# A change to a kernel

A Trainium2 kernel in raw Bass. Each change is traced through the code before it is run; then its result is given, and at the end why.

## The inputs

The reference program's inputs, by name, type and shape:

~~~text
x: float32 [4096, 256]
adj: float32 [4096, 4096]
L0_gnn_W: float32 [4, 64, 64]
L0_gnn_V: float32 [4, 2, 64, 1]
L0_gnn_enc_bn_gamma: float32 [256]
L0_gnn_enc_bn_beta: float32 [256]
L0_gnn_enc_mlp_W: float32 [256, 256]
L0_gnn_enc_mlp_b: float32 [256]
L0_gnn_enc_mlp_bn_gamma: float32 [256]
L0_gnn_enc_mlp_bn_beta: float32 [256]
L0_gnn_dec_mlp_W: float32 [256, 256]
L0_gnn_dec_mlp_b: float32 [256]
L0_gnn_dec_mlp_bn_gamma: float32 [256]
L0_gnn_dec_mlp_bn_beta: float32 [256]
~~~

## The kernel

This version passes the check below. Parts that the changes do not touch are left out, as marked.

~~~python
from contextlib import ExitStack
import concourse.bass as bass
from concourse import mybir
ALU = mybir.AluOpType
ACT = mybir.ActivationFunctionType
F32 = mybir.dt.float32
F16 = mybir.dt.float16
F8 = mybir.dt.float8e4
ds = bass.ds
P = 128
N = 4096
F = 256
H = 4
D = F // H
NT = N // P
NB = F // P
HP = 2
CH = 2048
NCH = N // CH
BK = 512
# ... lines 21 to 35 stand in the diff
def build(nc, xT, x, adjT, W, WT, V, enc_g, enc_b, encm_WT, encm_bias, encm_g, encm_b,
# ... lines 37 to 43 stand in the diff
        def sb(name, shape, dt=F32):
            return ctx.enter_context(nc.sbuf_tensor(name, shape, dt))
        def sem(name):
            return ctx.enter_context(nc.semaphore(name))
        vals = sb("vals", [P, NT, F])
        agg = sb("agg", [P, NB, N])
        ering = sb("ering", [P, RING, HP * CH])
# ... lines 51 to 56 stand in the diff
        vbd = sb("vbd", [P, NB, 2 * H])
        wenc = sb("wenc", [P, NB, F])
        wdec = sb("wdec", [P, NB, F])
        cols = sb("cols", [P, NB, 8])
        f2h = sb("f2h", [P, NT, H])
        dsm = sb("dsm", [P, 32])
        rsm = sb("rsm", [P, 32])
        ident = sb("ident", [P, P])
        ones16 = sb("ones16", [P, 2], F16)
        eps = sb("eps", [P, 2])
        stats = sb("stats", [P, NB, NC, 6])
        mv = sb("mv", [P, NB, 2])
        bnc = sb("bnc", [P, 3, NB, 4])
        lnst = sb("lnst", [P, NT, 6])
        lnmv = sb("lnmv", [P, NT, 2])
        lnsd = sb("lnsd", [P, NT, 2])
        degs = sb("degs", [P, GT, 8])
        ps = ctx.enter_context(nc.psum_tensor("ps", [P, 8, BK], F32))
        mask_w = io[:, 0:RING * CH // 4].rearrange("p (s n) -> p s n", s=RING)
        mask = io[:, 0:RING * CH // 4].bitcast(F8).rearrange("p (s n) -> p s n", s=RING)
        stage = io[:, 2048:6144].rearrange("p (s n) -> p s n", s=2)
        rden = io[:, 6144:8192]
        adjg_w = io[:, :].rearrange("p (s t n) -> p s t n", s=2, t=NT)
# ... lines 80 to 86 stand in the diff
        tmp_dec = f1b[:, :, :, :].rearrange("p a h (k n) -> p a (h k) n", n=BK)
        yc = ering[:, 0:2, :]
        xn = ering[:, 2:4, :].rearrange("p a (t f) -> p (a t) f", f=F)
        x1s = ering[:, 0:2, :].bitcast(F16).rearrange("p a (t c) -> p (a t) c", c=2 * F)
        dtmp = f1b[:, 0, :, :].rearrange("p h (k f) -> p (h k) f", f=F)
        utmp = f1b[:, 1, :, :].rearrange("p h (k f) -> p (h k) f", f=F)
        ybuf = agg[:, 0, :].rearrange("p (k f) -> p k f", f=F)
        s = {k: sem(k) for k in (
            "zeroed", "w_in", "mlp_in", "cols_in", "ident_set", "ones_set",
# ... lines 96 to 108 stand in the diff
        stage_in = [sem(f"stage_in{k}") for k in range(2)]
        adj_stored = [sem(f"adj_stored{k}") for k in range(RING)]
        adjg_in = [sem(f"adjg_in{k}") for k in range(2)]
        out_free = [sem(f"out_free{k}") for k in range(GT)]
        def first_visit(p):
            return p in (0, NB)
        def visit(p):
            return sum(first_visit(q) for q in range(p))
        def reload(p):
            return p - visit(p)
        def chunk(p):
            return (p % PASSES) // NB
# ... lines 121 to 147 stand in the diff
        @block.sync
        def _(sp):
            sp.wait_ge(s["zeroed"], 3)
            with nc.allow_non_contiguous_dma(reason="single columns of the small V"):
                for h in range(H):
                    rows, b, c = slice(D * (h % 2), D * (h % 2) + D), h // 2, D * (h % 2)
                    sp.dma_start(wtbd[rows, b, c:c + D], WT[h]).then_inc(s["w_in"], 16)
                    sp.dma_start(vbd[rows, b, h:h + 1], V[h, 0]).then_inc(s["w_in"], 16)
                    sp.dma_start(vbd[rows, b, H + h:H + h + 1], V[h, 1]).then_inc(s["w_in"], 16)
                    sp.dma_start(wm[rows, b, c:c + D], W[h]).then_inc(s["w_in"], 16)
# ... lines 158 to 164 left out
            def store_f1(c):
                sp.wait_ge(s["f1_copied"], (c + 1) * NC // NCH)
                sp.dma_start(f1_d[:, c * CH:(c + 1) * CH], f1row[:, c * CH:(c + 1) * CH])\
                    .then_inc(s["f1_stored"], 16)
                sp.wait_ge(s["f1_stored"], 16 * (c + 1))
            def load_f1(p):
                for h in range(HP):
                    src = f1_d[pair(p) * HP + h:pair(p) * HP + h + 1, chunk(p) * CH:(chunk(p) + 1) * CH]
                    sp.dma_start(f1b[:, p % 2, h, :], src.to_broadcast([P, CH])).then_inc(f1_in[p % 2], 16)
# ... lines 174 to 223 stand in the diff
                    sp.dma_start(den_d[pair(p) * HP + h:pair(p) * HP + h + 1, chunk(p) * CH:(chunk(p) + 1) * CH],
                                 rden[D * h:D * h + 1, :]).then_inc(s["den_stored"], 16)
                sp.wait_ge(s["den_stored"], 32 * (p + 1))
                for h in range(HP):
                    src = den_d[pair(p) * HP + h, chunk(p) * CH:(chunk(p) + 1) * CH]
                    sp.dma_start(dsm[D * h:D * h + D, :], src.rearrange("(q c) -> q c", c=32))\
# ... lines 230 to 238 left out
            def load_rec(p):
                for h in range(HP):
                    src = rec_d[pair(p) * HP + h:pair(p) * HP + h + 1, chunk(p) * CH:(chunk(p) + 1) * CH]
                    sp.dma_start(rden[D * h:D * h + D, :], src.to_broadcast([D, CH])).then_inc(s["rden_in"], 16)
            for p in range(2 * PASSES):
# ... lines 244 to 270 stand in the diff
            sp.wait_ge(s["e_used"], halves(2 * PASSES * NT))
            sp.dma_start(xn, x.rearrange("(t p) f -> p t f", p=P)).then_inc(s["xn_in"], 16)
            sp.wait_ge(s["agg_done"], 2 * PASSES)
            adj_v = adj8.rearrange("(t p) n -> p t n", p=P)
            def load_group(g, slot):
                sp.dma_start(adjg_w[:, slot, :, :], adj_v[:, :, ds(g * (GI // 4), GI // 4)]).then_inc(adjg_in[slot], 16)
            def store_group(g):
                for k in range(GT):
                    sp.wait_ge(s["y_ready"], GT * g + k + 1)
                    sp.dma_start(out[ds(g * GI + k * P, P), :], ybuf[:, k, :]).then_inc(out_free[k], 16)
            load_group(0, 0)
            load_group(1, 1)
            with sp.Fori(0, NG // 2 - 1) as gg:
                for v in range(2):
                    sp.wait_ge(s["u_full"], GT * (2 * gg + v + 1))
# ... lines 286 to 292 left out
        def _(pool):
# ... lines 294 to 299 left out
                               base=0, pattern=[[-1, P]], channel_multiplier=1).then_inc(s["ident_set"], 1)
            pool.memset(vx[:, :, :, :], 1.0).then_inc(s["ones_set"], 1)
            pool.memset(ones16[:, :], 1.0).then_inc(s["ones_set"], 1)
            pool.memset(eps[:, 0:1], EPS_BN).then_inc(s["ones_set"], 1)
# ... lines 304 to 321 stand in the diff
                        held(pool)
                        for h in range(HP):
                            pool.tensor_tensor(vd[:, h * D:(h + 1) * D], v[:, h * D:(h + 1) * D], his[h],
# ... lines 325 to 335 stand in the diff
                if p == PASSES:
                    pool.wait_ge(s["e_used"], halves(NT * PASSES))
                    pool.memset(vx[:, :, :, :], 0.0).then_inc(s["vx_zero"], 1)
                    pool.wait_ge(s["vx_zero"], 1)
                    pool.wait_ge(s["tr_copied"], NT // 2)
                steps(p, 0)
                with pool.Fori(1, ITS) as it:
                    steps(p, it)
# ... lines 344 to 379 stand in the diff
                act.activation(tmp[:, 0, slot + v, :], ps[:, bank + v, :], ACT.Exp, bias=b)
                act.activation(tmp[:, 1, slot + v, :], ps[:, bank + v, :], ACT.Relu, bias=b).then_inc(s[free], 1)
            def bn_sqrt(k):
                act.wait_ge(s["bn_mv"], k + 1)
                act.activation(bnc[:, k, :, 0], mv[:, :, 1], ACT.Sqrt, bias=eps[:, 0:1]).then_inc(s["bn_sd"], 1)
            def encoder():
# ... lines 386 to 394 left out
                with act.Fori(0, 2) as i:
                    for v in range(NC):
                        act.wait_ge(s["tr_full"], NC * i + v + 1)
# ... lines 398 to 426 left out
            def hi(g):
# ... lines 428 to 430 left out
            def lo(g):
                act.wait_ge(s["d_made"], g + 1)
                act.activation(x1s[:, 8 * g:8 * g + 8, F:2 * F], dtmp[:, 8 * (g % 2):8 * (g % 2) + 8, :],
                               ACT.Copy, scale=SCALE).then_inc(s["lo_made"], 1)
# ... lines 435 to 445 stand in the diff
            bn_sqrt(2)
            act.wait_ge(s["bn_step"], 4 * 3)
            for c in range(4):
                affine_out(c)
# ... lines 450 to 465 left out
            with act.Fori(0, NG) as g:
                for k in range(GT):
                    act.wait_ge(s["u_full"], GT * g + k + 1)
                    act.activation(utmp[:, k, :], ps[:, k, F:2 * F], ACT.Copy, scale=1.0 / SCALE)\
                        .then_inc(s["lo_scaled"], 1)
                    act.activation(degs[:, k, 0:1], ps[:, 4 + k, 0:1], ACT.Sqrt).then_inc(s["deg_sqrt"], 1)
                    act.wait_ge(s["y_step"], 3 * (GT * g + k) + 3)
# ... lines 473 to 475 left out
        def _(dve):
            dve.wait_ge(s["wv_done"], 1)
            dve.tensor_copy(wm[:, :, P:P + 2 * H],
                            ps[:, 0, 0:NB * 2 * H].rearrange("p (b c) -> p b c", b=NB)).then_inc(s["wv_copied"], 1)
            def f1_rows(c):
                for u in range(4):
                    dve.wait_ge(s["f1_full"], 4 * c + u + 1)
# ... lines 483 to 491 stand in the diff
                    for b in range(NB):
                        last = dve.tensor_scalar(f2h[:, ds(n, 1), b * HP:(b + 1) * HP],
                                                 bank[:, b:b + 1, P + H + b * HP:P + H + (b + 1) * HP],
# ... lines 495 to 554 stand in the diff
                    a = agg[rows, pair(p), chunk(p) * CH:(chunk(p) + 1) * CH].rearrange("p (k n) -> p k n", k=4)
                    banks = slice(4 * h, 4 * h + 4)
                    if p < PASSES:
                        dve.tensor_copy(a, ps[0:D, banks, :]).then_inc(s["evacuated"], 1)
                        dve.tensor_copy(rden[D * h:D * h + 1, :].rearrange("p (k n) -> p k n", k=4),
                                        ps[D:D + 1, banks, :]).then_inc(s["evacuated"], 1)
                    else:
                        k = HP * (p - PASSES) + h + 1
                        dve.tensor_scalar(a, ps[D * (1 - h):D * (1 - h) + D, banks, :], 1.0 / SCALE, None, ALU.mult)\
                            .then_inc(s["u_step"], 1)
                        dve.wait_ge(s["u_step"], k)
                        dve.tensor_tensor(a, ps[rows, banks, :], a, ALU.add).then_inc(s["evacuated"], 1)
            def reciprocals(p):
                dve.wait_ge(s["den_in"], 32 * (p + 1))
                dve.tensor_scalar(dsm[:, :], dsm[:, :], TINY, None, ALU.max).then_inc(s["rec_made"], 1)
                dve.wait_ge(s["rec_made"], 2 * p + 1)
                dve.reciprocal(rsm[:, :], dsm[:, :]).then_inc(s["rec_made"], 1)
            def normalise(p):
                dve.wait_ge(s["rden_in"], 32 * (p + 1))
                dve.wait_ge(s["evacuated"], evacuations(p))
                a = agg[:, pair(p), chunk(p) * CH:(chunk(p) + 1) * CH]
                if p < PASSES:
                    dve.tensor_tensor(a, a, rden[:, :], ALU.mult).then_inc(s["agg_done"], 1)
                    dve.wait_ge(s["agg_done"], p + 1)
                    for k in range(4):
                        c = chunk(p) * 4 + k
                        last = dve.bn_stats(stats[:, pair(p), c, :], agg[:, pair(p), c * BK:(c + 1) * BK])
                    return last
                dve.scalar_tensor_tensor(out=a, in0=a, scalar=1.0 / SCALE, in1=rden[:, :], op0=ALU.mult,
                                         op1=ALU.mult).then_inc(s["agg_done"], 1)
# ... lines 585 to 589 left out
            def bn_coefficients(k, gamma, beta):
                for b in range(NB):
                    last = dve.bn_aggr(mv[:, b, :], stats[:, b, :, :].rearrange("p c s -> p (c s)"))
                last.then_inc(s["bn_mv"], 1)
# ... lines 594 to 600 left out
            def h_piece(base, c, v, tmp, src, dst):
                for o in range(NB):
                    k, slot = base + 2 * c + o, 2 * v + o
# ... lines 604 to 613 left out
                    dve.bn_stats(stats[:, o, ds(c, 1), :], dst[:, o, cc]).then_inc(s["h_ready"], 1)
            def yc_piece(c, v):
                for o in range(NB):
                    k, slot = 2 * c + o, 4 + 2 * v + o
# ... lines 618 to 622 left out
                    dve.tensor_scalar(yc[:, o, ds(c * BK, BK)], r, -1.0, None, ALU.add).then_inc(s["yc_ready"], 1)
            def encoder():
                bn_coefficients(0, 0, 1)
                for cc in (slice(0, BK), slice(BK, N)):
                    for b in range(NB):
                        dve.tensor_scalar(agg[:, b, cc], agg[:, b, cc], bnc[:, 0, b, 1:2], bnc[:, 0, b, 3:4],
                                          ALU.mult, ALU.add).then_inc(s["xn_ready"], 1)
# ... lines 630 to 633 left out
                dve.wait_ge(s["h_ready"], 2 * NC)
                bn_coefficients(1, 3, 4)
                for c in range(NC):
                    for b in range(NB):
                        a = agg[:, b, c * BK:(c + 1) * BK]
                        dve.tensor_scalar(a, a, bnc[:, 1, b, 1:2], bnc[:, 1, b, 3:4], ALU.mult, ALU.add)\
                            .then_inc(s["em_ready"], 1)
            for p in range(2 * PASSES):
                if p == PASSES:
# ... lines 643 to 667 stand in the diff
            yc_piece(0, 0)
            with dve.Fori(0, NC // 2 - 1) as i:
                for v in range(2):
                    yc_piece(2 * i + v + 1, (v + 1) % 2)
                    h_piece(2 * NC, 2 * i + v, v, tmp_dec, yc, agg)
# ... lines 673 to 675 left out
            dve.wait_ge(s["h_ready"], 4 * NC)
            bn_coefficients(2, 6, 7)
            def sums(g):
                def tile_stats(j):
                    dve.wait_ge(s["sum_ready"], j + 1)
                    for t in range(2 * j, 2 * j + 2):
                        last = dve.bn_stats(lnst[:, t, :], vals[:, t, :])
                    return last
                for j in range(4 * g, 4 * g + 4):
                    dve.wait_ge(s["tr_full"], NT // 2 + j + 1)
# ... lines 686 to 693 left out
            def norm(g):
# ... lines 695 to 699 left out
                for t in range(8 * g, 8 * g + 8):
                    dve.tensor_scalar(vals[:, t, :], vals[:, t, :], lnmv[:, t, 0:1], lnsd[:, t, 1:2],
                                      ALU.subtract, ALU.mult).then_inc(s["x1_done"], 1)
            def rest(g):
# ... lines 704 to 707 left out
                dve.tensor_tensor(dtmp[:, 8 * (g % 2):8 * (g % 2) + 8, :], vals[:, t8, :], x1s[:, t8, 0:F],
                                  ALU.subtract).then_inc(s["d_made"], 1)
# ... lines 710 to 725 left out
            with dve.Fori(0, NG) as g:
                for k in range(GT):
# ... lines 728 to 756 left out
                    dve.reciprocal(lnsd[:, k, 1:2], degs[:, k, 7:8]).then_inc(s["fin_step"], 1)
                    dve.wait_ge(s["fin_step"], r + 1)
                    dve.wait_ge(out_free[k], 16 * g + 16)
                    dve.tensor_scalar(ybuf[:, k, :], utmp[:, k, :], lnmv[:, k, 0:1], lnsd[:, k, 1:2],
                                      ALU.subtract, ALU.mult).then_inc(s["y_ready"], 1)
        @block.tensor
        def _(pe):
            pe.wait_ge(s["w_in"], 16 * 4 * H)
            for b in range(NB):
                last = pe.matmul(ps[:, 0, b * 2 * H:(b + 1) * 2 * H], wtbd[:, b, :], vbd[:, b, :],
                                 start=True, stop=True)
            last.then_inc(s["wv_done"], 1)
            pe.wait_ge(s["wv_copied"], 1)
            def f1_rows(c):
                if c >= 4:
                    pe.wait_ge(s["f1_copied"], c - 3)
                if c % 2 == 0:
                    pe.wait_ge(x_in[c // 2], 16)
                for b in range(NB):
                    last = pe.matmul(ps[0:H, c % 4, :], wm[:, b, P:P + H], xTs[:, b, c * BK:(c + 1) * BK],
                                     start=(b == 0), stop=(b == NB - 1))
                last.then_inc(s["f1_full"], 1)
            for c in range(4):
                f1_rows(c)
            for n in range(NT):
                if n >= RING:
                    pe.wait_ge(s["xw_free"], n - RING + 1)
                if n % 8 == 0:
                    pe.wait_ge(x_in[n // 8], 16)
                for b in range(NB):
                    last = pe.matmul(ps[:, 4 + n % RING, b * (P + 2 * H):(b + 1) * (P + 2 * H)],
                                     xTs[:, b, n * P:(n + 1) * P], wm[:, b, :], start=True, stop=True)
                last.then_inc(s["xw_full"], 1)
            for c in range(4, NC):
                f1_rows(c)
# ... lines 792 to 828 stand in the diff
                    k = base + 2 * c + o
                    if k >= 4:
                        pe.wait_ge(s["z_free"], k - 3)
                    for b in range(NB):
                        last = pe.matmul(ps[:, k % 4, :], w[:, b, o * P:(o + 1) * P],
                                         src[:, b, c * BK:(c + 1) * BK], start=(b == 0), stop=(b == NB - 1))
                    last.then_inc(s["z_full"], 1)
            def transposes(c, bank):
                for q in range(2):
                    for t in range(2):
                        for b in range(NB):
                            n = 4 * c + 2 * q + t
                            last = pe.transpose(ps[:, bank + q, t * F + b * P:t * F + (b + 1) * P],
                                                agg[:, b, n * P:(n + 1) * P], ident[:, :])
                    last.then_inc(s["tr_full"], 1)
            for p in range(2 * PASSES):
                if p == PASSES:
                    pe.wait_ge(s["mlp_in"], 32)
                    pe.wait_ge(s["ident_set"], 2)
                    pe.wait_ge(s["evacuated"], evacuations(p - 1))
# ... lines 849 to 851 left out
                    pe.wait_ge(s["z_free"], 2 * NC)
# ... lines 853 to 857 left out
                    pe.wait_ge(s["tr_copied"], 2 * NC)
# ... lines 859 to 862 left out
            def y_chunk(c):
                pe.wait_ge(s["agg_done"], 2 * PASSES if c >= NC // NCH else 2 * PASSES - NB)
# ... lines 865 to 885 left out
            with pe.Fori(0, NG // 2) as gg:
                for v in range(2):
                    g = 2 * gg + v
                    pe.wait_ge(adjg_in[v], 16 * (gg + 1))
                    for k in range(GT):
                        pe.wait_ge(s["u_free"], GT * g + k + 1)
                        held(pe)
                        for t in range(NT):
# ... lines 894 to 897 left out
                            last = pe.matmul(ps[:, k, :], w, x1s[:, t, :], start=(t == 0), stop=(t == NT - 1))
# ... lines 899 to 924 left out
~~~

## The check

Each version is built for the chip and then run in the instruction-level simulator with its race detector on. The run must end, and the outputs must be finite and agree with the reference within bounds. A version can fail by a data race, a semaphore race, a deadlock, NaN or inf, wrong values, a read of memory that it has not written, or a refusal by the build. The simulator fills memory that was never written with NaN and refuses most reads of bytes that still belong to an earlier tile.

## Change 1, to the kernel above

~~~diff
--- before.py
+++ after.py
@@ -21,15 +21,17 @@
 NC = N // BK
 PASSES = NCH * NB
 RING = 4
-ITS = NT // RING
+CYCLE = 8
+ITS = NT // CYCLE
 EPS_BN = 1e-6
 EPS_LN = 1e-5
 EPS_NORM = 1e-12
 TINY = 1e-30
 SCALE = 2048.0
-STORED = 3
-SPLIT = 1
-MADE = RING - 1
+KEPT = [0, 3, 6]
+SPLIT = [2, 5]
+MADE = [u for u in range(CYCLE) if u not in KEPT]
+ALL = list(range(CYCLE))
 GI = 512
 NG = N // GI
 GT = GI // P
@@ -37,7 +39,7 @@
           decm_WT, decm_bias, decm_g, decm_b, out):
     adj8 = nc.dram_tensor("adj8", [N, N // 4], F32, kind="Internal").ap()
     f1_d = nc.dram_tensor("f1_d", [H, N], F32, kind="Internal").ap()
-    e_d = nc.dram_tensor("e_d", [PASSES * ITS * P, 2 * HP * CH], F16, kind="Internal").ap()
+    e_d = nc.dram_tensor("e_d", [PASSES * ITS * len(KEPT) * P, 2 * HP * CH], F16, kind="Internal").ap()
     den_d = nc.dram_tensor("den_d", [H, N], F32, kind="Internal").ap()
     rec_d = nc.dram_tensor("rec_d", [H, N], F32, kind="Internal").ap()
     with ExitStack() as ctx:
@@ -51,6 +53,7 @@
         f1b = sb("f1b", [P, 2, HP, CH])
         io = sb("io", [P, 8192])
         vx = sb("vx", [P, RING, HP, P])
+        vx16 = sb("vx16", [P, RING, 2 * P], F16)
         vd = sb("vd", [P, P])
         wm = sb("wm", [P, NB, P + 2 * H])
         wtbd = sb("wtbd", [P, NB, P])
@@ -80,7 +83,6 @@
         adjg = io[:, :].bitcast(F8).rearrange("p (s t n) -> p s t n", s=2, t=NT)
         ering16 = ering[:, :, :].bitcast(F16)
         split16 = io[:, 2048:6144].bitcast(F16)
-        vx16 = vx[:, :, :, :].rearrange("p s h m -> p s (h m)").bitcast(F16)
         xTs = ering[:, 2:4, :]
         f1row = agg[0:H, 0, :]
         tmp_enc = io[:, 2048:6144].rearrange("p (a k n) -> p a k n", a=2, n=BK)
@@ -96,13 +98,13 @@
             "wv_done", "wv_copied", "xw_full", "xw_free", "f1_full", "f1_copied", "f1_stored",
             "tanh_done", "e_ready", "p_ready", "e_used", "vx_ready", "mask_conv",
             "evacuated", "den_stored", "den_in", "rec_made", "rec_stored", "rden_in", "agg_done",
-            "stats_done", "split_step", "e_split", "e_stored", "split_done", "vx_zero", "v_step",
+            "stats_done", "split_step", "hi_split", "lo_split", "hi_stored", "lo_stored", "split_done", "vx_zero", "v_step",
             "em_ready", "u_step", "bn_mv", "bn_sd", "bn_step", "xn_ready", "z_full", "z_free", "elu_step", "y_step0",
             "h_ready", "y_full", "y_free", "yc_ready", "tr_full", "tr_copied", "emb_ready",
             "xn_in", "sum_ready", "ln_aggr", "ln_sd", "ln_rec", "x1_done", "hi_made",
             "d_made", "lo_made", "u_full", "u_free", "lo_scaled", "deg_step", "deg_sqrt", "y_step",
             "y_sqrt", "y_ready", "fin_step", "held")}
-        e_loaded = sem("e_loaded")
+        e_loaded = [sem(f"e_loaded{k}") for k in range(RING)]
         x_in = [sem(f"x_in{k}") for k in range(4)]
         f1_in = [sem(f"f1_in{b}") for b in range(2)]
         mask_in = [sem(f"mask_in{k}") for k in range(RING)]
@@ -121,27 +123,46 @@
         def pair(p):
             return p % NB
         def tile_of(it, u):
-            return it * RING + u
+            return it * CYCLE + u
+        def first_it(it):
+            return isinstance(it, int) and it == 0
+        def very_first(p, it, u):
+            return p == 0 and first_it(it) and u < RING
+        def computed(p):
+            return ALL if p < PASSES else MADE
+        def in_slot(p, u):
+            return [v for v in computed(p) if v % RING == u % RING]
         def made(p, it, u):
             if p < PASSES:
                 return NT * p + tile_of(it, u) + 1
-            return NT * PASSES + MADE * (ITS * (p - PASSES) + it) + u + 1
-        def made_before(p, it, u):
-            if p == PASSES and isinstance(it, int) and it == 0:
-                return NT * p - RING + u + 1
-            return made(p, it, u) - (RING if p < PASSES else MADE)
+            return NT * PASSES + len(MADE) * (ITS * (p - PASSES) + it) + MADE.index(u) + 1
+        def kept(p, it, u):
+            return len(KEPT) * (ITS * (p % PASSES) + it) + KEPT.index(u) + 1
+        def splits(p, it, u):
+            return len(SPLIT) * (ITS * (p - PASSES) + it) + SPLIT.index(u) + 1
+        def loads(p, it, u):
+            if p < PASSES:
+                return reload(p) * NT // RING + it * CYCLE // RING + u // RING + 1
+            us = in_slot(p, u)
+            return reload(PASSES) * NT // RING + len(us) * (ITS * (p - PASSES) + it) + us.index(u) + 1
+        def loaded(p, it, u):
+            us = [v for v in KEPT if v % RING == u % RING]
+            return len(us) * (ITS * (p - PASSES) + it) + us.index(u) + 1
+        def before(p, it, u, us=None):
+            mine = us(p, u) if us else [u % RING, u % RING + RING]
+            if mine.index(u):
+                return p, it, mine[mine.index(u) - 1]
+            if first_it(it):
+                return p - 1, ITS - 1, (us(p - 1, u) if us else mine)[-1]
+            return p, it - 1, mine[-1]
         def halves(tiles, h=HP - 1):
             return HP * (tiles - 1) + h + 1
-        def computed(p, u):
-            return p < PASSES or u != STORED
         def hi_lo(p):
             if p < PASSES - 1:
                 return agg[:, 0, CH:N].bitcast(F16), agg[:, 1, CH:N].bitcast(F16)
             return stage[:, 0, :].bitcast(F16), stage[:, 1, :].bitcast(F16)
         def evacuations(p):
             return 4 * (p + 1) if p < PASSES else 4 * PASSES + 2 * (p + 1 - PASSES)
-        def very_first(p, it):
-            return p == 0 and isinstance(it, int) and it == 0
         def held(eng):
             eng.sem_inc(s["held"], 1)
         block = ctx.enter_context(nc.Block())
@@ -174,50 +195,53 @@
             store_f1(0)
             load_f1(0)
             load_f1(1)
-            def bring_adj(p, it):
-                for u in range(RING):
+            def bring_adj(p, it, us=ALL):
+                for u in us:
                     n = tile_of(it, u)
                     k = visit(p) * NT + n
-                    if not (very_first(p, it) and u < 2):
+                    if not (very_first(p, it, u) and u < 2):
                         sp.wait_ge(s["mask_conv"], k - 1)
                     sp.dma_start(stage[:, u % 2, :], adjT[ds(n * P, P), chunk(p) * CH:(chunk(p) + 1) * CH])\
                         .then_inc(stage_in[u % 2], 16)
                     if u > 0:
-                        store_adj8(p, n - 1, u - 1)
-                    if u == 1:
-                        store_e_before(p, it)
-                store_adj8(p, tile_of(it, RING - 1), RING - 1)
-            def store_adj8(p, n, slot):
+                        store_adj8(p, it, u - 1)
+                    if u - 2 in KEPT:
+                        store_e(p, it, u - 2)
+                    if u == CYCLE - 1:
+                        store_adj8(p, it, u)
+                        if u - 1 in KEPT:
+                            store_e(p, it, u - 1)
+            def store_adj8(p, it, u):
+                n = tile_of(it, u)
                 sp.wait_ge(s["mask_conv"], visit(p) * NT + n + 1)
-                sp.dma_start(adj8[ds(n * P, P), chunk(p) * CH // 4:(chunk(p) + 1) * CH // 4], mask_w[:, slot, :])\
-                    .then_inc(adj_stored[slot], 16)
-            def load_masks(p, it):
-                for u in range(RING):
-                    if computed(p, u):
-                        n = tile_of(it, u)
-                        sp.wait_ge(s["p_ready"], halves(made_before(p, it, u)))
-                        sp.dma_start(mask_w[:, u, :], adj8[ds(n * P, P), chunk(p) * CH // 4:(chunk(p) + 1) * CH // 4])\
-                            .then_inc(mask_in[u], 16)
-                store_e_before(p, it)
-                if p == PASSES and isinstance(it, int) and it == 0:
-                    sp.wait_ge(s["e_stored"], 32 * PASSES * ITS)
-                if p >= PASSES:
-                    load_e(p, it)
-            def store_e(p, it):
-                sp.wait_ge(s["e_split"], ITS * p + it + 1)
-                for a in range(2):
-                    sp.dma_start(e_d[ds((ITS * p + it) * P, P), a * HP * CH:(a + 1) * HP * CH], hi_lo(p)[a])\
-                        .then_inc(s["e_stored"], 16)
-            def load_e(p, it):
-                sp.wait_ge(s["e_used"], halves(NT * p + RING * it + STORED - RING + 1))
-                sp.dma_start(ering16[:, STORED, :], e_d[ds((ITS * (p - PASSES) + it) * P, P), :])\
-                    .then_inc(e_loaded, 16)
-            def store_e_before(p, it):
-                if isinstance(it, int) and it == 0:
-                    if 1 <= p <= PASSES:
-                        store_e(p - 1, ITS - 1)
-                elif p < PASSES:
-                    store_e(p, it - 1)
+                sp.dma_start(adj8[ds(n * P, P), chunk(p) * CH // 4:(chunk(p) + 1) * CH // 4],
+                             mask_w[:, u % RING, :]).then_inc(adj_stored[u % RING], 16)
+            def load_masks(p, it, us=ALL):
+                for u in us:
+                    n = tile_of(it, u)
+                    if u in computed(p):
+                        sp.wait_ge(s["p_ready"], halves(made(*before(p, it, u, in_slot))))
+                        sp.dma_start(mask_w[:, u % RING, :], adj8[ds(n * P, P), chunk(p) * CH // 4:(chunk(p) + 1) * CH // 4])\
+                            .then_inc(mask_in[u % RING], 16)
+                    else:
+                        load_e(p, it, u)
+                    if p < PASSES:
+                        if u - RING in KEPT:
+                            store_e(p, it, u - RING)
+                        if u == CYCLE - 1:
+                            for v in KEPT:
+                                if v >= RING:
+                                    store_e(p, it, v)
+            def store_e(p, it, u):
+                k = kept(p, it, u)
+                for a, (made_it, stored) in enumerate((("hi_split", "hi_stored"), ("lo_split", "lo_stored"))):
+                    sp.wait_ge(s[made_it], k)
+                    sp.dma_start(e_d[ds((k - 1) * P, P), a * HP * CH:(a + 1) * HP * CH], hi_lo(p)[a])\
+                        .then_inc(s[stored], 16)
+            def load_e(p, it, u):
+                sp.wait_ge(s["e_used"], halves(NT * p + tile_of(it, u) - RING + 1))
+                sp.dma_start(ering16[:, u % RING, :], e_d[ds((kept(p, it, u) - 1) * P, P), :])\
+                    .then_inc(e_loaded[u % RING], 16)
             def spread_den(p):
                 sp.wait_ge(s["evacuated"], evacuations(p))
                 for h in range(HP):
@@ -244,27 +268,30 @@
                 tiles = bring_adj if first_visit(p) else load_masks
                 if p == 1:
                     for k in range(RING):
-                        sp.wait_ge(adj_stored[k], 16 * ITS)
+                        sp.wait_ge(adj_stored[k], 16 * NT // RING)
                 if p == NB + 1:
                     for k in range(RING):
-                        sp.wait_ge(adj_stored[k], 32 * ITS)
-                tiles(p, 0)
-                if p == 0:
-                    store_f1(1)
+                        sp.wait_ge(adj_stored[k], 32 * NT // RING)
+                if p == PASSES:
+                    for stored in ("hi_stored", "lo_stored"):
+                        sp.wait_ge(s[stored], 16 * kept(p - 1, ITS - 1, KEPT[-1]))
+                tiles(p, 0, ALL[:RING])
                 if 1 <= p <= PASSES:
                     spread_den(p - 1)
                 if p == PASSES:
                     spread_rec(p - 1)
+                tiles(p, 0, ALL[RING:])
+                if p == 0:
+                    store_f1(1)
                 if p > PASSES:
                     sp.wait_ge(s["agg_done"], p - 1)
                     load_rec(p - 1)
-                tiles(p, 1)
                 if 1 <= p < PASSES:
                     spread_rec(p - 1)
                 if 1 <= p and p + 1 < 2 * PASSES:
-                    sp.wait_ge(s["tanh_done"], halves(made(p - 1, ITS - 1, RING - 1 if p <= PASSES else MADE - 1)))
+                    sp.wait_ge(s["tanh_done"], halves(made(p - 1, ITS - 1, CYCLE - 1)))
                     load_f1(p + 1)
-                with sp.Fori(2, ITS) as it:
+                with sp.Fori(1, ITS) as it:
                     tiles(p, it)
             sp.wait_ge(s["agg_done"], 2 * PASSES - 1)
             load_rec(2 * PASSES - 1)
@@ -304,18 +331,19 @@
             pool.memset(eps[:, 1:2], EPS_LN).then_inc(s["ones_set"], 1)
             pool.wait_ge(s["ones_set"], 4)
             def steps(p, it):
-                for u in range(RING):
+                for u in ALL:
                     n = tile_of(it, u)
-                    m = NT * p + n
-                    if not very_first(p, it):
-                        pool.wait_ge(s["e_used"], halves(m - RING + 1))
+                    if not very_first(p, it, u):
+                        pool.wait_ge(s["e_used"], halves(NT * p + n - RING + 1))
                     v = vals[:, ds(n, 1), pair(p) * P:(pair(p) + 1) * P].rearrange("p a c -> p (a c)")
+                    w, w16 = vx[:, u % RING, :, :], vx16[:, u % RING, :]
                     if p < PASSES:
-                        pool.tensor_copy(vx[:, u, :, 0:D], v.rearrange("p (h d) -> p h d", h=HP))\
+                        pool.tensor_copy(w[:, :, 0:D], v.rearrange("p (h d) -> p h d", h=HP))\
                             .then_inc(s["vx_ready"], 1)
-                    elif u in (STORED, SPLIT):
-                        k = 2 * (ITS * (p - PASSES) + it) + (u > SPLIT)
-                        his = (vx16[:, u, 0:D], vx16[:, u, 3 * D:4 * D])
+                    elif u in KEPT + SPLIT:
+                        two = sorted(KEPT + SPLIT)
+                        k = len(two) * (ITS * (p - PASSES) + it) + two.index(u)
+                        his = (w16[:, 0:D], w16[:, 3 * D:4 * D])
                         for h in range(HP):
                             pool.tensor_copy(his[h], v[:, h * D:(h + 1) * D]).then_inc(s["v_step"], 1)
                         pool.wait_ge(s["v_step"], 4 * k + 2)
@@ -325,11 +353,11 @@
                                                ALU.subtract).then_inc(s["v_step"], 1)
                         pool.wait_ge(s["v_step"], 4 * k + 4)
                         held(pool)
-                        pool.tensor_scalar(vx16[:, u, D:3 * D], vd[:, :], SCALE, None, ALU.mult)\
+                        pool.tensor_scalar(w16[:, D:3 * D], vd[:, :], SCALE, None, ALU.mult)\
                             .then_inc(s["vx_ready"], 1)
                     else:
-                        pool.tensor_copy(vx[:, u, 0, 0:D], v[:, 0:D])
-                        pool.tensor_copy(vx[:, u, 1, D:P], v[:, D:P]).then_inc(s["vx_ready"], 1)
+                        pool.tensor_copy(w[:, 0, 0:D], v[:, 0:D])
+                        pool.tensor_copy(w[:, 1, D:P], v[:, D:P]).then_inc(s["vx_ready"], 1)
             for p in range(2 * PASSES):
                 if p == 0:
                     pool.wait_ge(s["xw_free"], NT)
@@ -344,36 +372,38 @@
         @block.scalar
         def _(act):
             def slot_free(p, it, u, h):
-                n = tile_of(it, u)
-                if very_first(p, it):
+                if very_first(p, it, u):
                     if u < 2:
-                        act.wait_ge(s["xw_free"], n + 1)
+                        act.wait_ge(s["xw_free"], u + 1)
                     else:
                         act.wait_ge(s["xw_free"], NT)
                         act.wait_ge(s["f1_copied"], NC)
-                elif u == SPLIT and p >= PASSES and not (p == PASSES and isinstance(it, int) and it == 0):
-                    act.wait_ge(s["split_done"], halves(ITS * (p - PASSES) + it, h))
-                else:
-                    act.wait_ge(s["e_used"], halves(NT * p + n - RING + 1, h))
-                    if u == STORED:
-                        act.wait_ge(s["e_split"], ITS * p + it)
-            def steps(p, it):
-                for u in range(RING):
-                    if computed(p, u):
+                    return
+                q, jt, v = before(p, it, u)
+                if q >= PASSES and v in SPLIT:
+                    act.wait_ge(s["split_done"], halves(splits(q, jt, v), h))
+                    return
+                act.wait_ge(s["e_used"], halves(NT * q + tile_of(jt, v) + 1, h))
+                if q < PASSES and v in KEPT:
+                    act.wait_ge(s["lo_split"], kept(q, jt, v))
+            def steps(p, it, us=ALL):
+                for u in us:
+                    if u in computed(p):
                         for h in range(HP):
                             k = pair(p) * HP + h
                             slot_free(p, it, u, h)
-                            act.activation(ering[:, u, h * CH:(h + 1) * CH], f1b[:, p % 2, h, :], ACT.Tanh,
+                            act.activation(ering[:, u % RING, h * CH:(h + 1) * CH], f1b[:, p % 2, h, :], ACT.Tanh,
                                            bias=f2h[:, ds(tile_of(it, u), 1), k], scale=0.5)\
                                 .then_inc(s["tanh_done"], 1)
                         for h in range(HP):
-                            e = ering[:, u, h * CH:(h + 1) * CH]
+                            e = ering[:, u % RING, h * CH:(h + 1) * CH]
                             act.wait_ge(s["tanh_done"], halves(made(p, it, u), h))
                             act.activation(e, e, ACT.Exp, scale=0.5).then_inc(s["e_ready"], 1)
             def elu_parts(k, v, full, free, room, bank, tmp, slot, bias):
                 act.wait_ge(s[full], k + 1)
                 if isinstance(k, int) and k == 0:
-                    act.wait_ge(s["e_stored"], 32 * PASSES * ITS)
+                    for stored in ("hi_stored", "lo_stored"):
+                        act.wait_ge(s[stored], 16 * kept(PASSES - 1, ITS - 1, KEPT[-1]))
                 if not (isinstance(k, int) and k < 4):
                     act.wait_ge(s[room], k - 3)
                 b = cols[:, v % 2, bias:bias + 1] if bias is not None else 0.0
@@ -435,11 +465,12 @@
             act.wait_ge(s["ones_set"], 4)
             for p in range(2 * PASSES):
                 act.wait_ge(f1_in[p % 2], 32 * (p // 2 + 1))
-                steps(p, 0)
+                steps(p, 0, ALL[:RING])
                 if p == PASSES:
                     act.wait_ge(s["cols_in"], 16 * 8)
                     bn_sqrt(0)
                     encoder()
+                steps(p, 0, ALL[RING:])
                 with act.Fori(1, ITS) as it:
                     steps(p, it)
             decoder()
@@ -483,9 +514,9 @@
                     dve.tensor_copy(agg[0:H, 0, (4 * c + u) * BK:(4 * c + u + 1) * BK], ps[0:H, u, :])\
                         .then_inc(s["f1_copied"], 1)
             f1_rows(0)
-            with dve.Fori(0, ITS) as it:
+            with dve.Fori(0, NT // RING) as it:
                 for u in range(RING):
-                    n = tile_of(it, u)
+                    n = it * RING + u
                     bank = ps[:, 4 + u, 0:NB * (P + 2 * H)].rearrange("p (b c) -> p b c", b=NB)
                     dve.wait_ge(s["xw_full"], n + 1)
                     dve.tensor_copy(vals[:, ds(n, 1), :].rearrange("p a (b c) -> p (a b) c", b=NB), bank[:, :, 0:P])
@@ -495,60 +526,69 @@
                                                  0.5, None, ALU.mult)
                     last.then_inc(s["xw_free"], 1)
             f1_rows(1)
-            def masks(p, it, us=range(RING)):
+            def masks(p, it, us=ALL):
                 for u in us:
-                    if not computed(p, u):
+                    if u not in computed(p):
                         continue
                     n = tile_of(it, u)
+                    slot = u % RING
                     if first_visit(p):
-                        dve.wait_ge(stage_in[u % 2], 16 * (visit(p) * NT // 2 + it * 2 + u // 2 + 1))
-                        if not very_first(p, it):
-                            dve.wait_ge(adj_stored[u], 16 * (visit(p) * ITS + it))
+                        dve.wait_ge(stage_in[u % 2], 16 * (visit(p) * NT // 2 + it * CYCLE // 2 + u // 2 + 1))
+                        if not very_first(p, it, u):
+                            dve.wait_ge(adj_stored[slot], 16 * (visit(p) * NT // RING + it * CYCLE // RING + u // RING))
                         held(dve)
-                        dve.tensor_copy(mask[:, u, :], stage[:, u % 2, :], saturate=False)\
+                        dve.tensor_copy(mask[:, slot, :], stage[:, u % 2, :], saturate=False)\
                             .then_inc(s["mask_conv"], 1)
                         dve.wait_ge(s["mask_conv"], visit(p) * NT + n + 1)
                     else:
-                        dve.wait_ge(mask_in[u], 16 * (reload(p) * ITS + it + 1))
+                        dve.wait_ge(mask_in[slot], 16 * loads(p, it, u))
                     for h in range(HP):
-                        e = ering[:, u, h * CH:(h + 1) * CH]
+                        e = ering[:, slot, h * CH:(h + 1) * CH]
                         dve.wait_ge(s["e_ready"], halves(made(p, it, u), h))
                         held(dve)
                         if p < PASSES:
-                            dve.tensor_tensor(e, e, mask[:, u, :], ALU.mult).then_inc(s["p_ready"], 1)
+                            dve.tensor_tensor(e, e, mask[:, slot, :], ALU.mult).then_inc(s["p_ready"], 1)
                         else:
-                            dve.scalar_tensor_tensor(out=e, in0=e, scalar=SCALE, in1=mask[:, u, :],
+                            dve.scalar_tensor_tensor(out=e, in0=e, scalar=SCALE, in1=mask[:, slot, :],
                                                      op0=ALU.mult, op1=ALU.mult).then_inc(s["p_ready"], 1)
-                    if p < PASSES and u == STORED:
-                        keep(p, it)
-                    if p >= PASSES and u == SPLIT and not (p == PASSES and isinstance(it, int) and it == 0):
-                        split(p, it)
-            def keep(p, it):
-                k = ITS * p + it
+                    if p < PASSES and u in KEPT:
+                        keep(p, it, u)
+                    if p >= PASSES and u in SPLIT and not (p == PASSES and first_it(it) and u < RING):
+                        split(p, it, u)
+            def keep(p, it, u):
+                k = kept(p, it, u)
                 hi, lo = hi_lo(p)
-                if not very_first(p, it):
-                    dve.wait_ge(s["e_stored"], 32 * k)
+                e = ering[:, u % RING, :]
+                first = p == 0 and first_it(it) and u == KEPT[0]
+                if first:
+                    dve.wait_ge(s["f1_copied"], NC)
+                    dve.wait_ge(s["f1_stored"], 32)
                 else:
-                    dve.wait_ge(s["f1_stored"], 32)
-                dve.wait_ge(s["p_ready"], halves(made(p, it, STORED)))
-                dve.tensor_scalar(hi, ering[:, STORED, :], SCALE, None, ALU.mult).then_inc(s["split_step"], 1)
-                dve.wait_ge(s["split_step"], k + 1)
-                dve.scalar_tensor_tensor(out=lo, in0=ering[:, STORED, :], scalar=SCALE, in1=hi,
-                                         op0=ALU.mult, op1=ALU.subtract).then_inc(s["e_split"], 1)
-            def split(p, it):
-                k = ITS * (p - PASSES) + it
-                parts = [(ering[:, SPLIT, h * CH:(h + 1) * CH], split16[:, h * CH:(h + 1) * CH],
+                    dve.wait_ge(s["hi_stored"], 16 * (k - 1))
+                dve.wait_ge(s["p_ready"], halves(made(p, it, u)))
+                dve.tensor_scalar(hi, e, SCALE, None, ALU.mult).then_inc(s["hi_split"], 1)
+                if not first:
+                    dve.wait_ge(s["lo_stored"], 16 * (k - 1))
+                dve.wait_ge(s["hi_split"], k)
+                dve.scalar_tensor_tensor(out=lo, in0=e, scalar=SCALE, in1=hi,
+                                         op0=ALU.mult, op1=ALU.subtract).then_inc(s["lo_split"], 1)
+            def split(p, it, u):
+                k = splits(p, it, u)
+                parts = [(ering[:, u % RING, h * CH:(h + 1) * CH], split16[:, h * CH:(h + 1) * CH],
                           split16[:, (HP + h) * CH:(HP + h + 1) * CH]) for h in range(HP)]
+                q, jt, v = before(p, it, u, lambda q, u: SPLIT)
                 for h, (e, hi, lo) in enumerate(parts):
-                    dve.wait_ge(s["p_ready"], halves(made(p, it, SPLIT), h))
-                    dve.wait_ge(s["e_used"], halves(NT * p + RING * it + SPLIT - RING + 1, h))
+                    dve.wait_ge(s["p_ready"], halves(made(p, it, u), h))
+                    if q >= PASSES:
+                        dve.wait_ge(s["e_used"], halves(NT * q + tile_of(jt, v) + 1, h))
                     dve.tensor_copy(hi, e).then_inc(s["split_step"], 1)
                 for h, (e, hi, lo) in enumerate(parts):
-                    dve.wait_ge(s["split_step"], PASSES * ITS + HP * k + h + 1)
+                    dve.wait_ge(s["split_step"], halves(k, h))
                     dve.tensor_tensor(lo, e, hi, ALU.subtract).then_inc(s["split_done"], 1)
             def evacuate(p):
                 if p == PASSES - 2:
-                    dve.wait_ge(s["e_stored"], 32 * ITS * (p + 1))
+                    for stored in ("hi_stored", "lo_stored"):
+                        dve.wait_ge(s[stored], 16 * kept(p, ITS - 1, KEPT[-1]))
                 for h in range(HP):
                     dve.wait_ge(s["e_used"], halves(NT * (p + 1), h))
                     rows = slice(D * h, D * h + D)
@@ -643,25 +683,26 @@
                     evacuate(p - 1)
                     masks(p, 0, (0, 1))
                     reciprocals(p - 1)
-                    masks(p, 0, (2,))
+                    masks(p, 0, (2, 3))
                     normalise(p - 1).then_inc(s["stats_done"], 1)
                     dve.wait_ge(s["stats_done"], 1)
                     dve.wait_ge(s["cols_in"], 16 * 8)
                     encoder()
-                    split(p, 0)
-                elif p:
+                    for u in SPLIT:
+                        if u < RING:
+                            split(p, 0, u)
+                else:
                     masks(p, 0, (0,))
-                    evacuate(p - 1)
+                    if p:
+                        evacuate(p - 1)
                     masks(p, 0, (1, 2, 3))
-                else:
-                    masks(p, 0)
+                masks(p, 0, (4, 5, 6, 7))
                 if 1 <= p < PASSES:
                     reciprocals(p - 1)
                 masks(p, 1)
-                masks(p, 2)
-                if 1 <= p and p != PASSES:
+                if p >= 1 and p != PASSES:
                     normalise(p - 1)
-                with dve.Fori(3, ITS) as it:
+                with dve.Fori(2, ITS) as it:
                     masks(p, it)
             evacuate(2 * PASSES - 1)
             normalise(2 * PASSES - 1)
@@ -792,37 +833,36 @@
             pe.wait_ge(s["xw_free"], NT)
             pe.wait_ge(s["f1_copied"], NC)
             def steps(p, it):
-                for u in range(RING):
-                    n = tile_of(it, u)
-                    m = NT * p + n
+                for u in ALL:
+                    slot = u % RING
                     fixed = isinstance(it, int)
-                    start, stop = fixed and it == 0 and u == 0, fixed and it == ITS - 1 and u == RING - 1
-                    pe.wait_ge(s["vx_ready"], m + 1)
-                    if not computed(p, u):
-                        pe.wait_ge(e_loaded, 16 * (ITS * (p - PASSES) + it + 1))
+                    start, stop = fixed and it == 0 and u == 0, fixed and it == ITS - 1 and u == CYCLE - 1
+                    pe.wait_ge(s["vx_ready"], NT * p + tile_of(it, u) + 1)
+                    if u not in computed(p):
+                        pe.wait_ge(e_loaded[slot], 16 * loaded(p, it, u))
                     for h in range(HP):
-                        if p >= PASSES and u == SPLIT:
-                            pe.wait_ge(s["split_done"], halves(ITS * (p - PASSES) + it + 1, h))
-                        elif computed(p, u):
+                        if p >= PASSES and u in SPLIT:
+                            pe.wait_ge(s["split_done"], halves(splits(p, it, u), h))
+                        elif u in computed(p):
                             pe.wait_ge(s["p_ready"], halves(made(p, it, u), h))
                         if start and p % PASSES:
-                            before = evacuations(p - 1) - evacuations(p - 2) if p > 1 else 4
-                            pe.wait_ge(s["evacuated"], evacuations(p - 1) - (HP - 1 - h) * before // HP)
+                            before_it = evacuations(p - 1) - evacuations(p - 2) if p > 1 else 4
+                            pe.wait_ge(s["evacuated"], evacuations(p - 1) - (HP - 1 - h) * before_it // HP)
                         for c in range(4):
                             bank = ps[:, 4 * h + c, :]
                             at = h * CH + c * BK
                             if p < PASSES:
-                                last = pe.matmul(bank[0:D + 1, :], vx[:, u, h, 0:D + 1], ering[:, u, at:at + BK],
+                                last = pe.matmul(bank[0:D + 1, :], vx[:, slot, h, 0:D + 1], ering[:, slot, at:at + BK],
                                                  start=start, stop=stop)
-                            elif u not in (SPLIT, STORED):
-                                last = pe.matmul(bank, vx[:, u, h, :], ering[:, u, at:at + BK],
+                            elif u not in KEPT + SPLIT:
+                                last = pe.matmul(bank, vx[:, slot, h, :], ering[:, slot, at:at + BK],
                                                  start=start, stop=stop)
                             else:
-                                parts = ering16[:, u, :] if u == STORED else split16
+                                parts = ering16[:, slot, :] if u in KEPT else split16
                                 for a in range(2):
-                                    last = pe.matmul(bank, vx16[:, u, h * P:(h + 1) * P],
+                                    last = pe.matmul(bank, vx16[:, slot, h * P:(h + 1) * P],
                                                      parts[:, a * HP * CH + at:a * HP * CH + at + BK],
-                                                     start=start, stop=stop and a == 1)
+                                                     start=start and a == 0, stop=stop and a == 1)
                         last.then_inc(s["e_used"], 1)
             def z_chunk(w, src, c, base):
                 for o in range(NB):
~~~

### Trace

1. The diff, hunk by hunk.
- Constants: `CYCLE = 8`, so ITS goes from 8 to 4. KEPT = [0, 3, 6], SPLIT = [2, 5], MADE = [1, 2, 4, 5, 7].
- `e_d` becomes 4*4*3*128 rows.
- `vx16` becomes its own SBUF tensor of [128, 4, 256] fp16, and the alias onto `vx` goes.
- Semaphores: `e_split` and `e_stored` become `hi_split`, `lo_split`, `hi_stored` and `lo_stored`; `e_loaded` becomes four.
- Index helpers: `made`, `kept`, `splits`, `loads`, `loaded`, `before`.
- Sync queue: `bring_adj`, `load_masks`, `store_e`, `load_e`, and the order of the pass loop, with `store_f1(1)` moved.
- Pool: `steps` writes `vx` or `vx16` by slot.
- Scalar: `slot_free`, `steps`, the split first trip, the `elu_parts` wait.
- Vector: `masks`, `keep`, `split`, `evacuate`, the pass loop.
- Tensor: `steps`, with `ering[:, slot]`, `vx16`, and `start=start and a == 0`.

2. Does SBUF still hold everything? In bytes per partition: vals 32768, agg 32768, ering 65536, f1b 32768 and io 32768 make 196608. vx 4096, vx16 2048, vd 512, wm 1088, wtbd 1024, vbd 64, wenc and wdec 4096, cols 64 bring 209600. f2h 512, dsm and rsm 256, ident 512, ones16 4, eps 8, stats 384, mv 16, bnc 96, lnst 768, lnmv and lnsd 512, degs 128 bring 212796. The Trainium skill's SBUF page gives 224 KiB less a 16 KiB descriptor scratch, about 208 KiB, which is 212992. The margin is 196 bytes. Rounding the odd sizes (4, 8, 16) up to 32 adds 68, and to 64 with bnc to 128 adds 196, which still just fits. No refusal follows from space.

3. Who writes `vx16` before its first matmul? For u in KEPT + SPLIT at p >= 4, Pool writes `w16[:, 0:D]`, `w16[:, 3 * D:4 * D]` and `w16[:, D:3 * D]`, that is columns 0:64, 192:256 and 64:192. All 256 columns are covered, and the last write increments `vx_ready`, which Tensor awaits. Nothing unwritten is read here.

4. Do the helper indices exist when the code is built? `MADE.index(u)` is reached at p >= 4 only for computed u or for `CYCLE - 1` = 7, which is in MADE. For p = 4, u = 4, `before(4, 0, 4, in_slot)` has mine = [4], and gives (3, 3, 4) from in_slot(3, 4) = [0, 4]. For u = 7, mine = [7], and the result is (3, 3, 7). `loaded` has slot lists [0], [3] and [6] for slots 0, 3 and 2. In `split`, before(4, 0, 2) gives (3, 3, 5), whose q < PASSES merely skips the wait. No Python exception shows.

5. The accumulation flags in the two-part branch: u = 0 is now KEPT, so the first tile of passes 4 to 7 has `start` true. `start=start and a == 0` makes only the first of the two matmuls on a bank clear it, and a = 1 adds. That closes.

6. First trips on the sync queue, p = 0. Before the loop stand `store_f1(0)`, `load_f1(0)` and `load_f1(1)`. `store_f1(0)` raises `f1_stored` to 16 and waits for it. The pass loop then calls `tiles(p, 0, ALL[:RING])`, which is `bring_adj(0, 0, [0, 1, 2, 3])`.
- u = 0: load stage slot 0.
- u = 1: load stage slot 1; `store_adj8(0, 0, 0)` waits `mask_conv` >= 1.
- u = 2: wait `mask_conv` >= 1, load stage slot 0; `store_adj8` of tile 1 waits `mask_conv` >= 2. Then `if u - 2 in KEPT` holds for 0, so `store_e(0, 0, 0)` runs and begins with a wait on `hi_split` >= kept(0, 0, 0) = 1.

7. Who raises `hi_split` to 1? Only `keep`, through `dve.tensor_scalar(hi, e, SCALE, None, ALU.mult).then_inc(s["hi_split"], 1)`. On Vector at p = 0 the `else` branch calls `masks(p, 0, (0,))`. It converts mask 0, multiplies both halves, and as u = 0 is in KEPT calls `keep(0, 0, 0)`. There `first` is true, so the queue waits `f1_copied` >= 8, met once `f1_rows(1)` has run, and then `dve.wait_ge(s["f1_stored"], 32)`.

8. Is `f1_stored` at 32 by then? Each `store_f1` adds 16, so 32 needs `store_f1(1)`. In the new pass loop it stands after `tiles(p, 0, ALL[RING:])`, under `if p == 0`. The sync queue reaches it only after both halves of the first cycle have been issued. It is stopped at the latest inside the first half: at u = 2 for `hi_split` >= 1, or already at u = 2's `store_adj8` of tile 1, which needs `mask_conv` = 2.

9. Which of the two stops it? Vector handles u = 0 whole, `keep` included, before converting mask 1, since `masks(p, 0, (1, 2, 3))` comes later. So `mask_conv` stays at 1 while `keep` waits. The u = 2 load passes its `mask_conv` >= 1, and then `store_adj8(0, 0, 1)` waits for `mask_conv` >= 2. This corrects step 6 on the exact halt: that wait is met first, and the `hi_split` wait behind it could not be met either.

10. Can anything else break the ring? `store_f1` is called on the sync queue alone, and lines 158 to 164 precede its definition. Its own wait, `16 * (c + 1)`, counts `f1_stored` from zero with one DMA per chunk, so a foreign increment would make that count meaningless. The old order had `keep` first at u = 3 with `STORED = 3`, and `tiles(0, 0)` of four tiles needed no `store_e`: `store_e_before(0, 0)` did nothing. All four masks were converted before that keep, so `store_f1(1)` was reached. With KEPT[0] = 0 that slack is gone.

11. Is the wait itself needed? `hi` is `agg[:, 0, CH:N]`, which overlaps the second chunk of `f1row` = `agg[0:H, 0, :]`. The wait guards a live source of `store_f1(1)`, so it is genuine and present in the code.

12. Does something fail sooner? Up to this point Scalar fills slots 0 and 1 after `xw_free`, and slots 2 and 3 after `xw_free` = 32 and `f1_copied` = 8, which protects `xTs` in `ering[:, 2:4]` as before. Mask slot 0 is read by `store_adj8(0)` after `mask_conv` = 1 and not rewritten until u = 4. No race precedes the stop.

13. The remaining places: in `load_masks` the kept tiles 0, 3 and 6 are stored at u = 4, 7 and 7, in counting order. `keep`, the first one apart, waits `hi_stored` at 16 * (k - 1) before it overwrites `hi`, and `lo_stored` at 16 * (k - 1) before it overwrites `lo`. Neither is reached by a run that halts in the first pass.

14. Weighing: the forecast is a hang, certain on every schedule. Vector waits in `keep(0, 0, 0)` for `f1_stored` = 32. The sync queue waits in `bring_adj` for `mask_conv` = 2, and only it can issue `store_f1(1)`, further down its own program. Scalar, Tensor and Pool then run dry behind them. The 196-byte SBUF margin is the only competing risk, and by the sum it fits.

Verdict before the run: it deadlocks (chance of passing: 2 in 100).

### Result

The version was refused by the build.

~~~text
AssertionError: ran out of SBUF while allocating tensor degs (dt.float32[128, 4, 8]); need 128B, have 96B (base=229248, top=229344)
  line 962, in kernel: build(nc, *args, out)
  line 76, in build: degs = sb("degs", [P, GT, 8])
  line 47, in sb: return ctx.enter_context(nc.sbuf_tensor(name, shape, dt))
~~~

## Trying a fix

The message says `degs` needs 128 bytes per partition and 96 remain: top 229344 less base 229248. The own tensor `vx16` (4 * 256 fp16, 2048 bytes) set this off; it cannot return to aliasing `vx`, because slots now alternate. A repair must find 32 bytes. `dsm` holds exactly 128 and its printed uses end with `reciprocals(PASSES - 1)`, long before `degs` starts, so `degs` can view it. The refusal hides two faults. Steps 8 and 9 found `store_f1(1)` behind the wait for `mask_conv` 2; it must precede the tiles. Also, in passes 4 to 7 a loaded slot holds hi of both heads in the bytes that `tanh` of head 0 overwrites, while `slot_free` awaits only head 0's `e_used`; it needs both.

~~~diff
--- before.py
+++ after.py
@@ -74,5 +74,5 @@
         lnmv = sb("lnmv", [P, NT, 2])
         lnsd = sb("lnsd", [P, NT, 2])
-        degs = sb("degs", [P, GT, 8])
+        degs = dsm[:, :].rearrange("p (k c) -> p k c", k=GT)
         ps = ctx.enter_context(nc.psum_tensor("ps", [P, 8, BK], F32))
         mask_w = io[:, 0:RING * CH // 4].rearrange("p (s n) -> p s n", s=RING)
@@ -276,4 +276,6 @@
                     for stored in ("hi_stored", "lo_stored"):
                         sp.wait_ge(s[stored], 16 * kept(p - 1, ITS - 1, KEPT[-1]))
+                if p == 0:
+                    store_f1(1)
                 tiles(p, 0, ALL[:RING])
                 if 1 <= p <= PASSES:
@@ -282,6 +284,4 @@
                     spread_rec(p - 1)
                 tiles(p, 0, ALL[RING:])
-                if p == 0:
-                    store_f1(1)
                 if p > PASSES:
                     sp.wait_ge(s["agg_done"], p - 1)
@@ -384,5 +384,6 @@
                     act.wait_ge(s["split_done"], halves(splits(q, jt, v), h))
                     return
-                act.wait_ge(s["e_used"], halves(NT * q + tile_of(jt, v) + 1, h))
+                both = q >= PASSES and v in KEPT
+                act.wait_ge(s["e_used"], halves(NT * q + tile_of(jt, v) + 1, HP - 1 if both else h))
                 if q < PASSES and v in KEPT:
                     act.wait_ge(s["lo_split"], kept(q, jt, v))
~~~

No allocation follows `degs`, so SBUF fits with 96 bytes left. `store_f1(1)` needs only `f1_copied` 8, which comes before any mask, so `keep(0, 0, 0)` gets its 32. The stronger `e_used` wait counts work that needs nothing later from Scalar. The old `dsm` uses are ordered before `degs` through `rec_made`, `rden_in` and `agg_done`. Risks: a left-out use of `dsm` or of `degs`, the division `it * CYCLE // RING` on a loop register, and left-out encoder lines. Chance of passing: 70 in 100.

The patched version passed the check.

The run confirms that the patched build fits and ends with right outputs; it was not run on a chip, and no hunk was tested alone. The patch cures the faults for the check. It holds back the first `stage` loads until `store_f1(1)` has completed, which no printed wait of theirs requires. "it must precede the tiles" is too strong: after the u = 1 wait for `mask_conv` 1 would do. "No allocation follows `degs`" is false: `ps` follows, in PSUM.

## Why change 1 failed

The rule is that SBUF tensors have to fit side by side in each partition, with their padding; the Trainium skill's SBUF page gives about 208 KiB usable. Before the change `vx16` was a bitcast view of `vx` and took no bytes of its own, so the earlier kernel fitted. The `top` in the message, 229344, lies 32 bytes below 224 KiB, which is 229376. The alignment of each tensor is not printed, so where the allocation starts stays an inference.

On a chip. The build refuses this version, so no program exists and nothing reaches a chip.

The trace in hindsight. Step 2 went wrong. It summed 212796 correctly, then set it against 212992 and wrote "No refusal follows from space." The SBUF page says only about 208 KiB, and the sum took that as exact to the byte, with a margin of 196. So near a limit known only approximately, a refusal stayed open. Step 14 repeated the dismissal: "by the sum it fits".

The hang of steps 6 to 9 and 14 holds in the printed code, but no version with it was run, since the build stops first. The patched version calls `store_f1(1)` before the first tiles, and so does not have it.

Step 13 left the slot waits of the passes from 4 on unchecked, because a run would halt in the first. The per-head wait in `slot_free` after a loaded slot stands there, where the two-part layout needs the wait for both heads. No run showed that race.

To carry over. When a change turns an SBUF view into a tensor of its own, add up the aligned sizes. If the total comes within a few hundred bytes of a limit stated only as approximate, rank a build refusal ahead of any run-time fault, since the build comes first.
